# A change to a kernel

A Trainium2 kernel in raw Bass. Each change is traced through the code before it is run; then its result is given, and at the end why.

## The inputs

From the reference program:

~~~python
kernel_name = 'mk_flamingo_gated_d1_seqx_r2_793fd1'
~~~

The reference program's inputs, by name, type and shape:

~~~text
x: float32 [4, 1024, 1024]
ctx_1024: float32 [4, 1024, 512]
g_xattn: float32 [1]
g_ffn: float32 [1]
L0_xattn_in_proj_w: float32 [1024, 512]
L0_xattn_conv_w: float32 [1024, 4]
L0_xattn_conv_b: float32 [1024]
L0_xattn_x_proj_w: float32 [64, 1024]
L0_xattn_dt_proj_w: float32 [1024, 32]
L0_xattn_dt_proj_b: float32 [1024]
L0_xattn_A_log: float32 [1024, 16]
L0_xattn_D: float32 [1024]
L0_ffn_gate_w: float32 [32, 1024]
L0_ffn_gate_bias: float32 [32]
L0_ffn_w1: float32 [32, 1024, 512]
L0_ffn_w2: float32 [32, 512, 1024]
L0_ffn_w3: float32 [32, 1024, 512]
L0_ffn_shared_gate: float32 [1024, 1024]
L0_ffn_shared_up: float32 [1024, 1024]
L0_ffn_shared_down: float32 [1024, 1024]
~~~

## The kernel

This version passes the check below. Parts that the changes do not touch are left out, as marked.

~~~python
from contextlib import ExitStack
import concourse.bass as bass
from concourse import mybir
P = 128
B, L, DM = 4, 1024, 512
DI, NST, DR, DC = 1024, 16, 32, 4
H, F, FS = 1024, 512, 1024
NE, TOPK, NG, TG = 32, 4, 4, 2
CAP = 2 * (2 * 512 * TOPK // NE)
NT = B * L
SCALE, EPS = 2.0, 1e-5
ET = DI // P
KD = DM // P
KH = H // P
# ... lines 15 to 17 left out
HB = 512
# ... lines 19 to 23 left out
TB = 32
NC = L // TB
GN = 4
NH = NST // 2
BAND = 8
ROW = NC * NH
SKEW = 2 * BAND * ROW + ROW
# ... lines 31 to 37 left out
def after(eng, sem, value):
    if isinstance(value, int):
        if value > 0:
            eng.wait_ge(sem, value)
    else:
        assert value.min_val > 0
        eng.wait_ge(sem, value)
# ... lines 45 to 61 left out
class Steps:
    def __init__(self, eng, sem, per):
        self.eng, self.sem, self.per, self.n, self.turn = eng, sem, per, 0, 0
# ... lines 65 to 70 left out
    def then(self, ins, gate=None):
# ... lines 72 to 74 left out
        if gate is not None:
            self.eng.sem_inc(gate, 1)
def inverse_root(st, dve, y, var, tmp):
    st.then(dve.tensor_scalar(tmp[:, 0:1], var, EPS, None, ALU.add))
    st.then(dve.tensor_scalar(tmp[:, 1:2].bitcast(I32), tmp[:, 0:1].bitcast(I32), 1, None, ALU.arith_shift_right))
    st.then(dve.tensor_scalar(y.bitcast(I32), tmp[:, 1:2].bitcast(I32), -1.0, float(0x5F3759DF), ALU.mult, ALU.add))
    for _ in range(NEWTON):
        st.then(dve.scalar_tensor_tensor(out=tmp[:, 1:2], in0=y, scalar=y, in1=tmp[:, 0:1], op0=ALU.mult, op1=ALU.mult))
        st.then(dve.tensor_scalar(tmp[:, 1:2], tmp[:, 1:2], -0.5, 1.5, ALU.mult, ALU.add))
        st.then(dve.tensor_tensor(y, y, tmp[:, 1:2], ALU.mult))
def inverse_roots(st, dve, y, var, tmp):
    st.then(dve.tensor_scalar(tmp[:, 0, :], var, EPS, None, ALU.add))
    st.then(dve.tensor_scalar(tmp[:, 1, :].bitcast(I32), tmp[:, 0, :].bitcast(I32), 1, None, ALU.arith_shift_right))
    st.then(dve.tensor_scalar(y.bitcast(I32), tmp[:, 1, :].bitcast(I32), -1.0, float(0x5F3759DF), ALU.mult, ALU.add))
    for _ in range(NEWTON):
        st.then(dve.tensor_tensor(tmp[:, 1, :], y, y, ALU.mult))
        st.then(dve.tensor_tensor(tmp[:, 1, :], tmp[:, 1, :], tmp[:, 0, :], ALU.mult))
        st.then(dve.tensor_scalar(tmp[:, 1, :], tmp[:, 1, :], -0.5, 1.5, ALU.mult, ALU.add))
        st.then(dve.tensor_tensor(y, y, tmp[:, 1, :], ALU.mult))
def mamba_inputs(nc, io, dr):
# ... lines 95 to 102 stand in the diff
        conv_w = sb("conv_w", [P, ET, DC])
        conv_b = sb("conv_b", [P, ET])
        dt_b = sb("dt_b", [P, ET])
        a_neg = sb("a_neg", [P, ET, NST + 1])
        ident = sb("ident1", [P, P])
        ctxT = sb("ctxT", [P, 2, KD, L])
        u = sb("u", [P, 2, ET, L])
        xd = sb("xd", [DR + 2 * NST, L])
        xds = sb("xd_split", [P, L], F32R)
        ebuf = sb("ebuf", [P, SR, L])
        rbuf = sb("rbuf", [P, SR, L])
# ... lines 114 to 127 stand in the diff
        psV = ctx.enter_context(nc.psum_tensor("psV", [P, L], F32))
        psW = ctx.enter_context(nc.psum_tensor("psD", [P, L], F32))
        psD = psW[0:DR + 2 * NST]
        vT = psV[:].rearrange("p (t c) -> p t c", c=P)
        s_w = sem("p1_weights")
        s_first = sem("p1_first_operands")
        s_w2 = sem("p1_in_proj_rest")
        s_ctx = sem("p1_ctx_loaded")
        s_psx = sem("p1_in_projected")
        s_cv = sem("p1_conv_steps")
        s_conv = sem("p1_conv_done")
        s_u = sem("p1_u_ready")
        s_xp = sem("p1_xproj_done")
        s_xd = sem("p1_xd_ready")
        s_xdhi = sem("p1_xd_heads")
# ... lines 143 to 149 stand in the diff
        s_exp = sem("p1_exp_done")
        s_ln = sem("p1_ln_done")
        s_cs = sem("p1_correction_steps")
        s_cor = sem("p1_correction")
        s_lc = sem("p1_log1p")
        s_dl = sem("p1_delta")
        s_du = sem("p1_du")
        s_dutr = sem("p1_du_transposed")
        s_duhi = sem("p1_du_heads")
        s_dulo = sem("p1_du_rests")
# ... lines 160 to 177 stand in the diff
        s_btz = sem("p1_b_bands_zero")
        s_zero = sem("p1_zero")
        s_a = sem("p1_a")
# ... lines 181 to 184 left out
        def steps(body):
            for s in range(Q + DUT + 1):
                body(s)
# ... lines 188 to 195 stand in the diff
            return u[:, (q // ET) % 2, q % ET, start:start + size]
        def times_u(eng, q):
# ... lines 198 to 211 stand in the diff
            ctx_src = io["ctxT"].rearrange("b (k p) l -> b p k l", p=P)
            sp.dma_start(w_in[:, :, 0:HB], w_src[:, :, 0:HB]).then_inc(s_first, 16)
            sp.dma_start(ctxT[:, 0, :, 0:HB], ctx_src[0][:, :, 0:HB]).then_inc(s_first, 16)
            for dst, src in ((w_x[:], io["w_x"].rearrange("(t p) k -> p t k", p=P)),
                             *((w_dt[k * DR:(k + 1) * DR], io["w_dt"]) for k in range(P // DR)),
                             (conv_w[:], io["conv_w"].rearrange("(t p) k -> p t k", p=P)),
                             (conv_b[:], io["conv_b"]), (dt_b[:], io["dt_b"]),
                             (a_neg[:], io["a_log_d"].rearrange("(t p) k -> p t k", p=P)), (ident[:], io["ident"])):
                sp.dma_start(dst, src).then_inc(s_w, 16)
            sp.dma_start(ctxT[:, 0, :, HB:L], ctx_src[0][:, :, HB:L]).then_inc(s_ctx, 16)
# ... lines 222 to 233 stand in the diff
            def store_u(q):
                sp.wait_ge(s_u, q + 1)
                sp.dma_start(dr["u"][q], u_at(q)).then_inc(s_ust[q % (2 * ET)], 16)
# ... lines 237 to 287 stand in the diff
            sp.wait_ge(s_ast, 16)
            sp.wait_ge(s_cst, 16 * B)
            sp.wait_ge(s_btst, 4 * P // TB * 16 * B)
            for s in s_ust:
# ... lines 292 to 302 stand in the diff
                    pe.wait_ge(s_ctx, b * 16 + 16)
                if q == 0 and hb == 1:
                    pe.wait_ge(s_ctx, 16)
                if q == HB // P and hb == 0:
                    pe.wait_ge(s_w2, 16)
                if hb == 0:
                    after(pe, s_conv, q - 1)
                for k in range(KD):
                    mm = pe.matmul(psX[q % 2][:, hb * HB:(hb + 1) * HB], w_in[:, k, et * P:(et + 1) * P],
                                   ctxT[:, b % 2, k, hb * HB:(hb + 1) * HB], start=(k == 0), stop=(k == KD - 1))
                if hb:
                    mm.then_inc(s_psx, 1)
            def dt_proj(q):
                et = q % ET
                if et == 0:
                    pe.wait_ge(s_xdhi, 2 * (q // ET + 1))
# ... lines 319 to 335 stand in the diff
                pe.wait_ge(s_u, q + 1)
                if q % ET == 0:
                    after(pe, s_xd, q // ET)
                    after(pe, s_xdlo, 2 * (q // ET))
                for hb in range(2):
# ... lines 341 to 388 stand in the diff
        @block.scalar
        def _(act):
            act.wait_ge(s_w, 16 * 10)
            act.activation(w_dts[:], w_dt, ACT.Copy).then_inc(s_wdhi, 1)
            act.activation(a_neg[:, :, 0:NST], a_neg[:, :, 0:NST], ACT.Exp).then_inc(s_a, 1)
            def low_rank(b):
# ... lines 395 to 397 left out
                after(act, s_dt, b * ET)
                for k in range(2):
                    act.activation(xds[k * DR:(k + 1) * DR, :], psD[0:DR, :], ACT.Copy).then_inc(s_xdhi, 1)
# ... lines 401 to 421 stand in the diff
                after(act, s_dulo, q)
                act.activation(duT[:, 0], du_bank(q), ACT.Copy).then_inc(s_duhi, 1)
            def softplus(q):
                et = q % ET
# ... lines 426 to 436 stand in the diff
                    act.wait_ge(s_abs, q + 1)
                    for e in (q - 1, q):
                        act.activation(ebuf[:, e % SR, :], ebuf[:, e % SR, :], ACT.Exp, scale=-1.0).then_inc(s_exp, 1)
            def log_pair(q):
                if q % 2:
                    act.wait_ge(s_exp, q + 1)
                    after(act, s_dl, q - SR + 1)
# ... lines 444 to 460 stand in the diff
        @block.vector
        def _(dve):
            dve.memset(zero[:], 0.0).then_inc(s_zero, 1)
# ... lines 464 to 486 stand in the diff
                dve.wait_ge(s_psx, q + 1)
                after(dve, s_ust[q % (2 * ET)], (q // (2 * ET)) * 16)
                after(dve, s_du, q - 2 * ET + 1)
                cv.start(q)
                cv.then(dve.tensor_scalar(u_at(q), px[:, :], conv_w[:, et, DC - 1:DC], conv_b[:, et:et + 1],
                                          ALU.mult, ALU.add))
                for k in range(1, DC):
                    ins = dve.scalar_tensor_tensor(out=u_at(q, k, L - k), in0=px[:, 0:L - k],
                                                   scalar=conv_w[:, et, DC - 1 - k:DC - k], in1=u_at(q, k, L - k),
                                                   op0=ALU.mult, op1=ALU.add)
                    if k < DC - 1:
                        cv.then(ins)
                    else:
                        ins.then_inc(s_conv, 1)
                cv.end()
            def correction(q):
# ... lines 503 to 506 left out
                cs.then(dve.tensor_scalar(cbuf[:], ebuf[:, q % SR, :], 1.0, 1.0, ALU.add, ALU.subtract))
                dve.tensor_tensor(ebuf[:, q % SR, :], ebuf[:, q % SR, :], cbuf[:], ALU.subtract).then_inc(s_cor, 1)
            def du_rest(q):
# ... lines 510 to 520 stand in the diff
                    dve.tensor_tensor(xds[(2 + k) * DR:(3 + k) * DR, :], psD[0:DR, :], f32(xds[0:DR, :]),
                                      ALU.subtract).then_inc(s_xdlo, 1)
# ... lines 523 to 535 stand in the diff
                    dve.wait_ge(s_w, 16 * 10)
                    dve.wait_ge(s_wdhi, 1)
# ... lines 538 to 553 stand in the diff
            def delta(q):
                e = q % SR
# ... lines 556 to 565 stand in the diff
    with ExitStack() as ctx:
        sb = lambda name, shape, dt=F32: ctx.enter_context(nc.sbuf_tensor(name, shape, dt))
        sem = Semaphores(nc, ctx)
        NU = B * ET
        SETS = NU * NST
        PARTS = 4
        CP = NC // PARTS
        HR = 4
        AHEAD, BEHIND = 3, 6
        GATED, SKIPPED = 1, 6
        ident = sb("ident2", [P, P])
        skip = sb("skip", [P, P])
        gate = sb("gate2", [P, 1])
        m = sb("m", [P, 2, TB, NC, NH], F32R)
        duT = sb("du_taps", [P, NC, P], F32R)
        c = sb("c", [P, NST, L])
        ad = sb("ad", [P, 2, NST + 1])
        dl = sb("dl", [P, 2, L])
        dbu = sb("dbu", [P, 2, GN, L])
        h = sb("h", [P, HR, L])
        aux = sb("aux", [P, ET, P])
        da = [ctx.enter_context(nc.psum_tensor(f"da{i}", [P, L], F32)) for i in range(2)]
        psb = ctx.enter_context(nc.psum_tensor("psb", [P, CP, TB, GN], F32))
        psy = ctx.enter_context(nc.psum_tensor("psy", [P, ET, P], F32))
# ... lines 590 to 595 left out
        s_cl = [sem(f"p2_c_loaded{n}") for n in range(NST)]
# ... lines 597 to 611 left out
        def units(body):
            for i in range(NU):
                for n in range(NST):
                    body(i, n, i * NST + n)
        @block.sync
        def _(sp):
# ... lines 618 to 621 left out
            def load_du(i, r):
                after(sp, s_mm, (i - 1) * NST + NST - PARTS + r + 1 if i else 0)
                for part in range(2):
                    for twin in range(2):
                        sp.dma_start(f32(duT[part * 2 * TB + twin:(part + 1) * 2 * TB:2, r * CP:(r + 1) * CP, :]),
                                     dr["duT"][i, twin][:, r * CP:(r + 1) * CP, :]).then_inc(s_du[r], 16)
            def load_m(b, half):
                if b:
                    sp.wait_ge(s_mm, (b * ET - 1) * NST + (half + 1) * NH)
                else:
                    sp.wait_ge(s_zero, 2)
                for part in range(2):
                    for a in range(TB // BAND):
                        band = dr["bT"][b, part, half]
# ... lines 636 to 645 left out
            def load_silu(i):
                sp.wait_ge(s_skip, i + 1)
                sp.dma_start(aux[:], dr["szT"][i]).then_inc(s_szl, 16)
# ... lines 649 to 693 left out
        def _(act):
            act.dma_start(gate[:], io["g_x"].partition_broadcast(P)).then_inc(s_c, 16)
            act.dma_start(ident[:], io["ident"]).then_inc(s_c, 16)
            act.wait_ge(s_c, 32)
            act.activation(gate[:], gate[:], ACT.Tanh).then_inc(s_gate, 1)
            def copy_input(k):
# ... lines 700 to 704 left out
                act.activation(dbu[:, g % 2].rearrange("p n (t c) -> p n t c", c=NC)[:, :, :, r * CP:(r + 1) * CP],
                               psb[:].rearrange("p c t n -> p n t c"), ACT.Copy).then_inc(s_ev, 1)
            def unit(i, n, k):
# ... lines 708 to 710 left out
                act.activation(da[k % 2][:, :], dl[:, i % 2, :], ACT.Exp, scale=ad[:, i % 2, n:n + 1]).then_inc(s_da, 1)
                copy_input(k + AHEAD)
                if n == 2:
                    after(act, s_skip, i)
                    act.activation(skip[:], ident[:], ACT.Copy, scale=ad[:, i % 2, NST:NST + 1]).then_inc(s_sk, 1)
# ... lines 716 to 719 left out
        def _(dve):
            dve.memset(f32(m[:, 0]), 0.0).then_inc(s_zero, 1)
            def gate_tile(i):
                dve.wait_ge(s_szl, i * 16 + 16)
                dve.wait_ge(s_ys, i * NST + NST)
                dve.scalar_tensor_tensor(out=aux[:], in0=psy[:], scalar=gate[:, 0:1], in1=aux[:],
                                         op0=ALU.mult, op1=ALU.mult).then_inc(s_gated, 1)
            def unit(i, n, k):
# ... lines 728 to 730 left out
                dve.tensor_tensor_scan(h[:, k % HR, :], da[k % 2][:, :], dbu[:, (k // GN) % 2, k % GN, :], 0.0, ALU.mult,
                                       ALU.add).then_inc(s_scan, 1)
# ... lines 733 to 747 left out
        def _(pe):
            pe.wait_ge(s_c, 32)
            def multiply_b(k):
# ... lines 751 to 753 left out
                if k % (ET * NST) in (0, NH):
                    pe.wait_ge(s_m[k % (ET * NST) // NH], (i // ET + 1) * 2 * TB // BAND * 16)
                after(pe, s_ev, k)
                for j in range(CP):
                    mm = pe.matmul(psb[:, j], duT[:, r * CP + j, :], m[:, g // 2, :, r * CP + j, g % 2 * GN:(g % 2 + 1) * GN], start=True, stop=True)
                mm.then_inc(s_mm, 1)
            def add_state(k):
# ... lines 761 to 764 left out
                for t in range(ET):
                    mm = pe.matmul(psy[:, t, :], h[:, k % HR, t * P:(t + 1) * P], ident[:], is_transpose=True,
                                   start=(n == 0 and t % 4 == 0), stop=(n == NST - 1 and t % 4 == 3))
                mm.then_inc(s_ys, 1)
# ... lines 769 to 771 left out
                if 0 <= n - SKIPPED < ET // 2:
                    for t in (2 * (n - SKIPPED), 2 * (n - SKIPPED) + 1):
                        mm = pe.matmul(psy[:, t, :], ut[:, t * P:(t + 1) * P], skip[:], start=False, stop=False)
                    if n == SKIPPED + ET // 2 - 1:
                        mm.then_inc(s_skip, 1)
# ... lines 777 to 781 left out
def shared_pass(nc, io, dr, part, slots, weights, out=None):
    route = part == 0
    with ExitStack() as ctx:
        nm = lambda name: f"{name}_s{part}"
        sb = lambda name, shape, dt=F32: ctx.enter_context(nc.sbuf_tensor(nm(name), shape, dt))
        ps = lambda name, shape: ctx.enter_context(nc.psum_tensor(nm(name), shape, F32))
        named = Semaphores(nc, ctx)
        sem = lambda name: named(nm(name))
# ... lines 790 to 794 left out
        ident = sb("ident", [P, P])
# ... lines 796 to 802 left out
        if route:
            psX = ps("psXT", [P, 2, 4, P])
# ... lines 805 to 811 left out
            bias = sb("bias", [P, NE])
# ... lines 813 to 818 left out
            stats, mv, root, rstd = sb("stats", [P, 12]), sb("mv", [P, 2]), sb("root", [P, 2]), sb("rstd", [P, 1])
# ... lines 820 to 944 left out
        if route:
            @block.gpsimd
            def _(pool):
# ... lines 948 to 951 left out
                def add_x(j, par):
                    pool.wait_ge(s_x[par], j * 32 + 32)
                    pool.tensor_tensor(xt[:, par, :], xt[:, par, :], xin[:, par, :], ALU.add).then_inc(s_add, 1)
# ... lines 955 to 958 left out
                def pair(j):
                    for par in range(2):
# ... lines 961 to 963 left out
                        if not (isinstance(j, int) and j == 0):
                            pool.wait_ge(s_sct[par], j * 16 * TOPK)
                            pool.tensor_tensor(tok[:, par:par + 1], tok[:, par:par + 1], step[:], ALU.add).then_inc(s_tok, 1)
# ... lines 967 to 976 left out
        else:
            @block.gpsimd
            def _(pool):
# ... lines 980 to 982 left out
                def pair(j):
                    for par in range(2):
                        t = j * 2 + par
                        after(pool, s_sum, (t - 2) * SUMS + TOPK if not isinstance(t, int) or t >= 2 else 0)
                        pool.tensor_copy(si[:, par, :], slots[:, bass.ds(t * TOPK, TOPK)]).then_inc(s_si, 1)
# ... lines 988 to 995 left out
        def _(pe):
# ... lines 997 to 999 left out
            def x_transpose(t, par):
                pe.wait_ge(s_xn, t + 1)
                after(pe, s_xlo, 2 * t)
                for k in range(KH):
                    mm = pe.transpose(psX[:, k // 4, k % 4, :], xn[:, par, k * P:(k + 1) * P], ident[:])
                mm.then_inc(s_xtr, 1)
            def product(dst, lhs, rhs, done):
                for n, (l, r) in enumerate(zip(lhs, rhs)):
                    pe.matmul(dst, l[0], r[0], start=(n == 0), stop=False)
                    pe.matmul(dst, l[0], r[1], start=False, stop=False)
                    mm = pe.matmul(dst, l[1], r[0], start=False, stop=(n == len(lhs) - 1))
                if done is not None:
                    mm.then_inc(done, 1)
# ... lines 1013 to 1022 left out
            def pair(j):
                for par in range(2):
# ... lines 1025 to 1033 left out
                    if route:
                        after(pe, s_posr, t)
                        for k in range(KH):
                            mm = pe.matmul(psR[:, 0:NE], xTf[:, par, k, :], gw[:, k, :], start=(k == 0), stop=(k == KH - 1))
                        mm.then_inc(s_lg, 1)
# ... lines 1039 to 1056 left out
            def h_transpose(t):
                pe.wait_ge(s_h, t + 1)
                after(pe, s_hlo, t)
                for k in range(KF):
                    mm = pe.transpose(psH[:, k, :], sg[:, k * P:(k + 1) * P], ident[:])
                mm.then_inc(s_htr, 1)
# ... lines 1063 to 1068 left out
        def _(act):
            act.wait_ge(s_c, 16 * NCONST)
            act.activation(gate[:], gate[:], ACT.Tanh).then_inc(s_tanh, 1)
            def x_head(t, par, j):
# ... lines 1073 to 1075 left out
                for hb in range(2):
                    ks = slice(4 * hb, 4 * hb + 4)
                    act.activation(xT[:, par, 0, ks, :], psX[:, hb], ACT.Copy).then_inc(s_xhi, 1)
                    act.activation(xTf[:, par, ks, :], psX[:, hb], ACT.Copy).then_inc(s_xhi, 1)
            def pair(j):
                for par in range(2):
# ... lines 1082 to 1084 left out
                    if route:
# ... lines 1086 to 1088 left out
                        act.activation(th[:], psR[:, 0:NE], ACT.Tanh, scale=0.5).then_inc(s_th, 1)
# ... lines 1090 to 1093 left out
                    act.activation(sg[:], psG[:], ACT.Silu).then_inc(s_sg, 1)
                    if route and not last:
                        x_head(t + 1, 1 - par, j + par)
            def h_head(t):
                act.wait_ge(s_htr, t + 1)
                after(act, s_d, t)
                act.activation(hT[:, 0], psH[:], ACT.Copy).then_inc(s_hhi, 1)
            def scaled_out(t, j, par):
                act.wait_ge(s_d, t + 1)
                after(act, s_acst[par], j * 16)
                act.activation(ac[:, par, :], psO[:], ACT.Copy, scale=gate[:, 0:1]).then_inc(s_ac, 1)
            if route:
                x_head(0, 0, 0)
            for m in range(3):
                for half in range(2):
                    act.wait_ge(s_raw[m % 2][half], 16 * (m // 2 + 1))
                    act.activation(wsp[:, m, 0, halves[half]], raw[:, m % 2, halves[half]], ACT.Copy).then_inc(s_whi, 1)
# ... lines 1111 to 1252 left out
def experts(nc, io, dr):
    with ExitStack() as ctx:
        sb = lambda name, shape, dt=F32: ctx.enter_context(nc.sbuf_tensor(name, shape, dt))
        ps = lambda name, shape: ctx.enter_context(nc.psum_tensor(name, shape, F32))
        sem = Semaphores(nc, ctx)
# ... lines 1258 to 1262 left out
        ident = sb("ident4", [P, P])
# ... lines 1264 to 1367 left out
        def _(pe):
            pe.wait_ge(s_c, 16)
            def transpose_round(kind, t, hb, n, bank, e):
# ... lines 1371 to 1376 left out
                for k in range(4):
                    mm = pe.transpose(psT[bank][:, k, :], src[:, k * P:(k + 1) * P], ident[:])
                mm.then_inc(s_tr, 1)
            def product(dst, lhs, rhs, done, ks, ready=None):
                for k in ks:
# ... lines 1382 to 1386 left out
                    mm = pe.matmul(dst, l[1], r[0], start=False, stop=(k == len(lhs) - 1))
# ... lines 1388 to 1530 left out
    dr = {k: dt("scratch_" + k, s) for k, s in dict(
        a=(ET, P, NST + 1), x1=(TT, P, H), gated=(B, L, H), u=(B * ET, P, L), dl=(B * ET, P, L), szT=(B * ET, P, ET, P),
        c=(B, NST, L), xn=(NT, H), acc=(TT, P, H), ob=(NE * CAP, H)).items()}
# ... lines 1534 to 1543 left out
def kernel(x, ctx_1024, g_xattn, g_ffn, L0_xattn_in_proj_w, L0_xattn_conv_w, L0_xattn_conv_b, L0_xattn_x_proj_w,
# ... lines 1545 to 1551 left out
    arrays = dict(
# ... lines 1553 to 1556 left out
        ident=np.eye(P, dtype=np.float32), tri=np.triu(np.ones((P, P), np.float32), 1),
# ... lines 1558 to 1562 left out
    io = {k: nc.dram_tensor("in_" + k, a.shape, mybir.dt.from_np(a.dtype), kind="ExternalInput").ap()
# ... lines 1564 to 1568 left out
~~~

## The check

Each version is built for the chip and then run in the instruction-level simulator with its race detector on. The run must end, and the outputs must be finite and agree with the reference within bounds. A version can fail by a data race, a semaphore race, a deadlock, NaN or inf, wrong values, a read of memory that it has not written, or a refusal by the build. The simulator fills memory that was never written with NaN and refuses most reads of bytes that still belong to an earlier tile.

## Change 1, to the kernel above

~~~diff
--- before.py
+++ after.py
@@ -95,8 +95,17 @@
     with ExitStack() as ctx:
         sb = lambda name, shape, dt=F32: ctx.enter_context(nc.sbuf_tensor(name, shape, dt))
         sem = Semaphores(nc, ctx)
-        Q, SR, ZG = B * ET, 4, 4
-        USILU, XP, ZS, SZT, DT, LOG, DUT = 1, 2, ZG, ZG + 1, ET + 2, ET + 4, ET + 6
+        Q, SR, ZG, ZR = B * ET, 4, 2, 4
+        USILU, XP, DT, LOG, DUT = 1, 1, ET + 2, ET + 4, ET + 6
+        def z_steps(g):
+            if g < ET:
+                a = 1 + 3 * (g // 2) + g % 2
+                return (a, a), (a + 1, a + 1)
+            a = 13 + (g - ET) * 5 // 2
+            return (a, a + 1), (a + 2, a + 3)
+        counted = {ZG * g + i: (z_steps(g)[0][i], z_steps(g)[1][i]) for g in range(Q // ZG) for i in range(ZG)}
+        z_counted = [[k for k in range(Q) if counted[k][0] == s] for s in range(Q + DUT + 1)]
+        z_gated = [[k for k in range(Q) if counted[k][1] == s] for s in range(Q + DUT + 1)]
         w_in = sb("w_in", [P, KD, DI])
         w_x = sb("w_x", [P, ET, DR + 2 * NST])
         w_dts = sb("w_dt_split", [P, DI], F32R)
@@ -114,14 +123,13 @@
         lbuf = sb("lbuf", [P, SR, L])
         cbuf = sb("cbuf", [P, L])
         w_dt = cbuf[:, 0:DI]
-        xs = sb("xs", [P, L])
-        xz = sb("xz", [P, 2, L])
-        szT = sb("szT", [P, ET, P])
+        xz = sb("xz", [P, ZR, L])
         duT = sb("duT", [P, 2, ET, P], F32R)
         bT = sb("bT", [P, 2, 2, ET, NH], F32R)
+        bF = sb("bF", [P, ET, NST])
         zero = sb("zero1", [P, ROW])
         stats = sb("stats", [P, 12])
-        mv = sb("mv", [P, ZG, 2])
+        mv = sb("mv", [P, 2, ZG, 2])
         rstd = sb("rstd", [P, 2, 2, ZG])
         root = sb("root", [P, 2, ZG])
         psX = [ctx.enter_context(nc.psum_tensor(f"psX{i}", [P, L], F32)) for i in range(2)]
@@ -143,7 +151,6 @@
         s_xdlo = sem("p1_xd_rests")
         s_wdhi = sem("p1_dt_weight_heads")
         s_wdlo = sem("p1_dt_weight_rests")
-        s_relu = sem("p1_relu_done")
         s_cst = sem("p1_c_stored")
         s_dt = sem("p1_step_sizes")
         s_abs = sem("p1_abs_done")
@@ -160,18 +167,18 @@
         s_dust = [sem(f"p1_du_stored{i}") for i in range(2)]
         s_st = [sem(f"p1_delta_stored{i}") for i in range(SR)]
         s_ust = [sem(f"p1_u_stored{i}") for i in range(2 * ET)]
-        s_xs = sem("p1_x_loaded_for_stats")
         s_bn = sem("p1_bn_stats")
         s_fence = sem("p1_dve_gate")
         s_mv = sem("p1_mean_and_variance")
         s_rt = sem("p1_root_steps")
         s_z = sem("p1_z_scales")
-        s_xz = [sem(f"p1_xz_loaded{i}") for i in range(2)]
+        s_xz = [sem(f"p1_x_loaded{i}") for i in range(ZR)]
         s_sz = sem("p1_gate")
         s_sztr = sem("p1_gate_transposed")
         s_szev = sem("p1_gate_copied")
-        s_szst = sem("p1_gate_stored")
+        s_szst = [sem(f"p1_gate_stored{i}") for i in range(ZR)]
         s_bttr = sem("p1_b_transposed")
+        s_bf = sem("p1_b_copied")
         s_bthi = sem("p1_b_heads")
         s_btlo = sem("p1_b_rests")
         s_btst = sem("p1_b_stored")
@@ -188,8 +195,6 @@
         def on_tile(s, lag, do):
             if 0 <= s - lag < Q:
                 do(s - lag)
-        def passed(s, lag):
-            return min(max(s - lag + 1, 0), Q)
         def batch_at(s, et):
             return s // ET - 1 if s % ET == et and 0 < s // ET <= B else None
         def u_at(q, start=0, size=L):
@@ -198,14 +203,10 @@
             eng.wait_ge(s_dl, q + 1)
             eng.tensor_tensor(ebuf[:, q % SR, :], rbuf[:, q % SR, :], u_at(q), ALU.mult).then_inc(s_du, 1)
         tail = lambda q: q >= Q - LOG
-        late = lambda q: q >= Q - ET
+        drain = lambda s: s >= Q
         def du_bank(q):
-            bank = psX[q % 2] if q + DUT >= Q else psV
+            bank = psX[q % 2] if drain(q + DUT) else psV
             return bank[:].rearrange("p (t c) -> p t c", c=P)
-        def dt_bank(q):
-            return psW if late(q) and q % 2 else psV
-        def b_before(s):
-            return min(max((s - 4) // ET, 0), B)
         @block.sync
         def _(sp):
             w_src = io["w_in"].rearrange("(k p) e -> p k e", p=P)
@@ -222,12 +223,9 @@
             sp.dma_start(w_in[:, :, HB:DI], w_src[:, :, HB:DI]).then_inc(s_w2, 16)
             def x_tile(q):
                 return io["x"][q // ET, (q % ET) * P:(q % ET + 1) * P, :]
-            def load_stats(q):
-                after(sp, s_bn, q)
-                sp.dma_start(xs[:], x_tile(q)).then_inc(s_xs, 16)
-            def load_z(q):
-                after(sp, s_sztr, q - 1)
-                sp.dma_start(xz[:, q % 2, :], x_tile(q)).then_inc(s_xz[q % 2], 16)
+            def load_x(k):
+                after(sp, s_szst[k % ZR], (k // ZR) * 16)
+                sp.dma_start(xz[:, k % ZR, :], x_tile(k)).then_inc(s_xz[k % ZR], 16)
             def load_ctx(b):
                 after(sp, s_psx, (b - 1) * ET)
                 sp.dma_start(ctxT[:, b % 2], ctx_src[b]).then_inc(s_ctx, 16)
@@ -237,51 +235,54 @@
             def store_c(b):
                 sp.wait_ge(s_xd, b + 1)
                 sp.dma_start(dr["c"][b], xd[DR + NST:DR + 2 * NST, :]).then_inc(s_cst, 16)
-            def store_b(b):
-                sp.wait_ge(s_bthi, b + 1)
-                sp.wait_ge(s_btlo, b + 1)
-                if b == 0:
-                    sp.wait_ge(s_btz, 16)
-                for part in range(2):
-                    for twin in range(2):
-                        for k in range(P // TB):
-                            band = dr["bT"][b, part]
-                            diagonal = bass.AP(band.tensor, band.offset + twin * BAND * ROW + k * ET * NH,
-                                               [[SKEW, TB], [TB * SKEW, 2], [1, ET * NH]])
-                            sp.dma_start(diagonal, f32(bT[k::P // TB, part]).rearrange("t h j n -> t h (j n)"))\
-                                .then_inc(s_btst, 16)
+            def store_b(b, part, twin):
+                if part == 0 and twin == 0:
+                    sp.wait_ge(s_bthi, b + 1)
+                    sp.wait_ge(s_btlo, b + 1)
+                    sp.wait_ge(s_btz, 16 * (b + 1))
+                for k in range(P // TB):
+                    band = dr["bT"][b, part]
+                    diagonal = bass.AP(band.tensor, band.offset + twin * BAND * ROW + k * ET * NH,
+                                       [[SKEW, TB], [TB * SKEW, 2], [1, ET * NH]])
+                    sp.dma_start(diagonal, f32(bT[k::P // TB, part]).rearrange("t h j n -> t h (j n)")).then_inc(s_btst, 16)
             def store_delta(q):
                 sp.wait_ge(s_dl, q + 1)
                 sp.dma_start(dr["dl"][q], rbuf[:, q % SR, :]).then_inc(s_st[q % SR], 16)
-            def store_gate(q):
-                sp.wait_ge(s_szev, q + 1)
-                sp.dma_start(dr["szT"][q], szT[:]).then_inc(s_szst, 16)
+            def store_gate(k):
+                sp.wait_ge(s_szev, k + 1)
+                sp.dma_start(dr["szT"][k].rearrange("p t c -> p (t c)"), xz[:, k % ZR, :]).then_inc(s_szst[k % ZR], 16)
             def store_du(q):
                 for part, ready in ((0, s_duhi), (1, s_dulo)):
                     sp.wait_ge(ready, q + 1)
                     sp.dma_start(dr["duT"][q, part].rearrange("t (k j) e -> (t k) j e", j=ET), f32(duT[:, part]))\
                         .then_inc(s_dust[part], 16)
-            def clear_b():
+            def clear_b(b):
                 sp.wait_ge(s_zero, 1)
-                bands = dr["bT"].rearrange("b c h z -> (b c h z)").rearrange("(p r z) -> p r z", p=P, z=ROW)
+                bands = dr["bT"][b].rearrange("c h z -> (c h z)").rearrange("(p r z) -> p r z", p=P, z=ROW)
                 sp.dma_start(bands, zero[:].unsqueeze(1).to_broadcast([P, bands.shape[1], ROW])).then_inc(s_btz, 16)
             def step(s):
-                on_tile(s, 0, load_stats)
-                if s == 3:
-                    clear_b()
-                on_tile(s, DUT, store_du)
+                on_tile(s, LOG + 1, store_delta)
+                for g in range(2, Q // ZG):
+                    if z_steps(g)[0][0] - 1 == s:
+                        for i in range(ZG):
+                            load_x(ZG * g + i)
                 if s % ET == 1 and s // ET + 1 < B:
                     load_ctx(s // ET + 1)
+                if s % ET == 3 and s // ET < B:
+                    clear_b(s // ET)
+                on_tile(s, DUT, store_du)
                 on_tile(s, XP, store_u)
-                on_tile(s, LOG + 1, store_delta)
-                b = batch_at(s, 3)
+                b = batch_at(s, 2)
                 if b is not None:
                     store_c(b)
-                b = batch_at(s, 4)
-                if b is not None:
-                    store_b(b)
-                on_tile(s, ZS - 1, load_z)
-                on_tile(s, SZT, store_gate)
+                for i in range(4):
+                    b = batch_at(s, 4 + i)
+                    if b is not None:
+                        store_b(b, i // 2, i % 2)
+                for k in z_gated[s]:
+                    store_gate(k)
+            for k in range(2 * ZG):
+                load_x(k)
             steps(step)
             sp.wait_ge(s_a2, 1)
             sp.dma_start(dr["a"].rearrange("t p n -> p t n"), a_neg[:]).then_inc(s_ast, 16)
@@ -292,11 +293,18 @@
                 sp.wait_ge(s, 16 * B // 2)
             for s in s_st:
                 sp.wait_ge(s, 16 * Q // SR)
-            for s in (*s_dust, s_szst):
+            for s in s_dust:
                 sp.wait_ge(s, 16 * Q)
+            for s in s_szst:
+                sp.wait_ge(s, 16 * Q // ZR)
         @block.tensor
         def _(pe):
             pe.wait_ge(s_first, 32)
+            readers = []
+            def take_v(*then):
+                for sem_, n in readers:
+                    pe.wait_ge(sem_, n)
+                readers[:] = then
             def in_proj(q, hb):
                 b, et = q // ET, q % ET
                 if et == 0 and hb == 0 and b:
@@ -319,17 +327,9 @@
                     pe.wait_ge(s_xdlo, 2 * (q // ET + 1))
                 if q == 0:
                     pe.wait_ge(s_wdlo, 2)
-                if dt_bank(q) is psV:
-                    after(pe, s_duhi, min(passed(q + DT, DUT), Q - DUT))
-                    after(pe, s_dulo, min(passed(q + DT, DUT), Q - DUT))
-                    after(pe, s_szev, passed(q + DT - 1, SZT))
-                    after(pe, s_bthi, b_before(q + DT))
-                    after(pe, s_btlo, b_before(q + DT))
-                else:
-                    pe.wait_ge(s_xd, B)
-                after(pe, s_abs, q - 1 if late(q) and q > Q - ET else q)
+                take_v((s_abs, q + 1))
                 for hb in range(2):
-                    mm = pe.matmul(dt_bank(q)[:, hb * HB:(hb + 1) * HB], w_dts[:, et * P:(et + 1) * P],
+                    mm = pe.matmul(psV[:, hb * HB:(hb + 1) * HB], w_dts[:, et * P:(et + 1) * P],
                                    xds[:, hb * HB:(hb + 1) * HB], start=True, stop=True)
                 mm.then_inc(s_dt, 1)
             def x_proj(q):
@@ -341,48 +341,50 @@
                     mm = pe.matmul(psD[:, hb * HB:(hb + 1) * HB], w_x[:, q % ET, :], u_at(q, hb * HB, HB),
                                    start=(q % ET == 0), stop=(q % ET == ET - 1))
                 mm.then_inc(s_xp, 1)
-            def gate_transpose(q):
-                pe.wait_ge(s_sz, q + 1)
-                after(pe, s_szev, q)
-                after(pe, s_abs, passed(q + SZT, DT))
-                after(pe, s_relu, passed(q + SZT, DT) - (Q - ET))
-                after(pe, s_bthi, b_before(q + SZT))
-                after(pe, s_btlo, b_before(q + SZT))
+            def gate_transpose(k):
+                pe.wait_ge(s_sz, k + 1)
+                take_v((s_szev, k + 1))
                 for t in range(ET):
-                    mm = pe.transpose(vT[:, t, :], xz[:, q % 2, t * P:(t + 1) * P], ident[:])
+                    mm = pe.transpose(vT[:, t, :], xz[:, k % ZR, t * P:(t + 1) * P], ident[:])
                 mm.then_inc(s_sztr, 1)
             def b_transpose(b):
                 pe.wait_ge(s_xd, b + 1)
-                after(pe, s_szev, passed((b + 1) * ET + 3, SZT))
-                after(pe, s_abs, passed((b + 1) * ET + 3, DT))
-                after(pe, s_relu, passed((b + 1) * ET + 3, DT) - (Q - ET))
+                take_v((s_bf, b + 1))
                 for t in range(ET):
                     mm = pe.transpose(vT[:, t, 0:NST], xd[DR:DR + NST, t::ET], ident[DR:DR + NST, DR:DR + NST])
                 mm.then_inc(s_bttr, 1)
             def du_transpose(q):
                 pe.wait_ge(s_du, q + 1)
-                if q + DUT < Q:
-                    after(pe, s_szev, passed(q + DUT - 1, SZT))
-                    after(pe, s_abs, passed(q + DUT - 1, DT))
-                    after(pe, s_bthi, b_before(q + DUT))
-                    after(pe, s_btlo, b_before(q + DUT))
+                if not drain(q + DUT):
+                    take_v((s_dulo, q + 1))
                 else:
-                    pe.wait_ge(s_conv, Q)
-                    pe.wait_ge(s_duhi, q - 1)
-                    pe.wait_ge(s_dulo, q - 1)
+                    pe.wait_ge(s_conv, Q - 1 + q % 2)
+                    if drain(q + DUT - 2):
+                        pe.wait_ge(s_dulo, q - 1)
                 for t in range(ET):
                     mm = pe.transpose(du_bank(q)[:, t, :], ebuf[:, q % SR, t::ET], ident[:])
                 mm.then_inc(s_dutr, 1)
             def step(s):
                 if s == 1:
                     pe.wait_ge(s_w, 16 * 10)
-                on_tile(s, DUT, du_transpose)
-                on_tile(s, 0, lambda q: in_proj(q, 0))
-                on_tile(s, DT, dt_proj)
-                on_tile(s, 0, lambda q: in_proj(q, 1))
-                on_tile(s, SZT, gate_transpose)
+                if drain(s):
+                    on_tile(s, DT, dt_proj)
+                    on_tile(s, DUT, du_transpose)
+                else:
+                    on_tile(s, DUT, du_transpose)
+                    on_tile(s, 0, lambda q: in_proj(q, 0))
+                    on_tile(s, DT, dt_proj)
+                    if s < DT:
+                        for k in z_gated[s][:1]:
+                            gate_transpose(k)
+                    on_tile(s, 0, lambda q: in_proj(q, 1))
+                if s >= DT:
+                    for k in z_gated[s][:1]:
+                        gate_transpose(k)
                 on_tile(s, XP, x_proj)
-                b = batch_at(s, 3)
+                for k in z_gated[s][1:]:
+                    gate_transpose(k)
+                b = batch_at(s, 2)
                 if b is not None:
                     b_transpose(b)
             steps(step)
@@ -401,21 +403,22 @@
                 act.activation(xd[:, :], psD, ACT.Copy).then_inc(s_xd, 1)
             def b_head(b):
                 act.wait_ge(s_bttr, b + 1)
+                after(act, s_btlo, b)
+                act.activation(bF[:], vT[:, :, 0:NST], ACT.Copy).then_inc(s_bf, 1)
+                act.wait_ge(s_bf, b + 1)
                 after(act, s_btst, b * 4 * P // TB * 16)
-                act.activation(bT[:, 0], vT[:, :, 0:NST].rearrange("p j (h n) -> p h j n", n=NH), ACT.Copy).then_inc(s_bthi, 1)
+                act.activation(bT[:, 0], bF[:].rearrange("p j (h n) -> p h j n", n=NH), ACT.Copy).then_inc(s_bthi, 1)
             def u_silu(q):
                 act.wait_ge(s_conv, q + 1)
                 act.activation(u_at(q), u_at(q), ACT.Silu).then_inc(s_u, 1)
-            def z_silu(q):
-                et, par = q % ZG, (q // ZG) % 2
-                act.wait_ge(s_z, q // ZG + 1)
-                act.wait_ge(s_xz[q % 2], (q // 2) * 16 + 16)
-                act.activation(xz[:, q % 2, :], xz[:, q % 2, :], ACT.Silu, bias=rstd[:, par, 1, et:et + 1],
-                               scale=rstd[:, par, 0, et:et + 1]).then_inc(s_sz, 1)
-            def gate_copy(q):
-                act.wait_ge(s_sztr, q + 1)
-                after(act, s_szst, q * 16)
-                act.activation(szT[:], vT, ACT.Copy).then_inc(s_szev, 1)
+            def z_silu(k):
+                i, par = k % ZG, (k // ZG) % 2
+                act.wait_ge(s_z, k // ZG + 1)
+                act.activation(xz[:, k % ZR, :], xz[:, k % ZR, :], ACT.Silu, bias=rstd[:, par, 1, i:i + 1],
+                               scale=rstd[:, par, 0, i:i + 1]).then_inc(s_sz, 1)
+            def gate_copy(k):
+                act.wait_ge(s_sztr, k + 1)
+                act.activation(xz[:, k % ZR, :], psV[:, :], ACT.Copy).then_inc(s_szev, 1)
             def du_head(q):
                 act.wait_ge(s_dutr, q + 1)
                 after(act, s_dust[0], q * 16)
@@ -426,11 +429,8 @@
                 act.wait_ge(s_dt, q + 1)
                 after(act, s_st[q % SR], (q // SR) * 16)
                 after(act, s_dutr, q - SR + 1)
-                if not late(q):
-                    act.activation(rbuf[:, q % SR, :], psV[:, :], ACT.Relu, bias=dt_b[:, et:et + 1])
-                else:
-                    act.wait_ge(s_relu, q + 1 - (Q - ET))
-                act.activation(ebuf[:, q % SR, :], dt_bank(q)[:, :], ACT.Abs, bias=dt_b[:, et:et + 1]).then_inc(s_abs, 1)
+                act.activation(rbuf[:, q % SR, :], psV[:, :], ACT.Relu, bias=dt_b[:, et:et + 1])
+                act.activation(ebuf[:, q % SR, :], psV[:, :], ACT.Abs, bias=dt_b[:, et:et + 1]).then_inc(s_abs, 1)
             def exp_pair(q):
                 if q % 2:
                     act.preload_act_table_set("natural_log_exp_and_others")
@@ -444,17 +444,32 @@
                     for e in (q - 1, q):
                         act.activation(lbuf[:, e % SR, :], ebuf[:, e % SR, :], ACT.Ln, bias=1.0).then_inc(s_ln, 1)
             def step(s):
-                on_tile(s, DUT, du_head)
-                on_tile(s, DT + 1, log_pair)
-                on_tile(s, USILU, u_silu)
-                on_tile(s, ZS, z_silu)
-                b = batch_at(s, 2)
+                b = batch_at(s, 1)
                 if b is not None:
                     low_rank(b)
-                on_tile(s, DT, softplus)
+                if drain(s):
+                    on_tile(s, DT + 1, log_pair)
+                    on_tile(s, USILU, u_silu)
+                    on_tile(s, DT, softplus)
+                    on_tile(s, DUT, du_head)
+                else:
+                    on_tile(s, DUT, du_head)
+                    on_tile(s, DT + 1, log_pair)
+                    if s < DT:
+                        for k in z_gated[s]:
+                            z_silu(k)
+                        for k in z_gated[s][:1]:
+                            gate_copy(k)
+                    on_tile(s, USILU, u_silu)
+                if s >= DT:
+                    for k in z_gated[s]:
+                        z_silu(k)
+                if not drain(s):
+                    on_tile(s, DT, softplus)
                 on_tile(s, DT, exp_pair)
-                on_tile(s, SZT, gate_copy)
-                b = batch_at(s, 3)
+                for k in z_gated[s][0 if s >= DT else 1:]:
+                    gate_copy(k)
+                b = batch_at(s, 2)
                 if b is not None:
                     b_head(b)
             steps(step)
@@ -464,23 +479,23 @@
             cv = Steps(dve, s_cv, DC - 1)
             cs = Steps(dve, s_cs, 1)
             rt = Steps(dve, s_rt, 3 + 4 * NEWTON)
-            def gate_stats(q):
-                dve.wait_ge(s_xs, q * 16 + 16)
-                after(dve, s_mv, q)
-                dve.bn_stats(stats[:, 0:6], xs[:, 0:HB])
-                dve.bn_stats(stats[:, 6:12], xs[:, HB:L]).then_inc(s_bn, 1)
-                dve.wait_ge(s_bn, q + 1)
+            def gate_stats(k):
+                i, par = k % ZG, (k // ZG) % 2
+                dve.wait_ge(s_xz[k % ZR], (k // ZR) * 16 + 16)
+                after(dve, s_mv, k)
+                dve.bn_stats(stats[:, 0:6], xz[:, k % ZR, 0:HB])
+                dve.bn_stats(stats[:, 6:12], xz[:, k % ZR, HB:L]).then_inc(s_bn, 1)
+                dve.wait_ge(s_bn, k + 1)
                 dve.sem_inc(s_fence, 1)
-                if q % ZG == 0:
-                    after(dve, s_z, q // ZG)
-                dve.bn_aggr(mv[:, q % ZG, :], stats[:, :]).then_inc(s_mv, 1)
+                after(dve, s_z, k // ZG - 1)
+                dve.bn_aggr(mv[:, par, i, :], stats[:, :]).then_inc(s_mv, 1)
             def gate_scales(g):
                 rt.start(g)
                 dve.wait_ge(s_mv, g * ZG + ZG)
                 after(dve, s_sz, (g - 1) * ZG)
-                inverse_roots(rt, dve, rstd[:, g % 2, 0, :], mv[:, :, 1], root)
+                inverse_roots(rt, dve, rstd[:, g % 2, 0, :], mv[:, g % 2, :, 1], root)
                 rt.end()
-                dve.scalar_tensor_tensor(out=rstd[:, g % 2, 1, :], in0=mv[:, :, 0], scalar=-1.0,
+                dve.scalar_tensor_tensor(out=rstd[:, g % 2, 1, :], in0=mv[:, g % 2, :, 0], scalar=-1.0,
                                          in1=rstd[:, g % 2, 0, :], op0=ALU.mult, op1=ALU.mult).then_inc(s_z, 1)
             def convolve(q):
                 et, px = q % ET, psX[q % 2]
@@ -510,11 +525,11 @@
                 dve.wait_ge(s_duhi, q + 1)
                 after(dve, s_dust[1], q * 16)
                 dve.tensor_tensor(duT[:, 1], du_bank(q), f32(duT[:, 0]), ALU.subtract).then_inc(s_dulo, 1)
-            def relu(q):
-                dve.wait_ge(s_dt, q + 1)
-                after(dve, s_st[q % SR], (q // SR) * 16)
-                dve.tensor_scalar(rbuf[:, q % SR, :], dt_bank(q)[:, :], dt_b[:, q % ET:q % ET + 1], 0.0, ALU.add,
-                                  ALU.max).then_inc(s_relu, 1)
+            def delta_sum(q):
+                e = q % SR
+                dve.wait_ge(s_lc, q + 1)
+                dve.tensor_tensor(rbuf[:, e, :], rbuf[:, e, :], lbuf[:, e, :], ALU.add).then_inc(s_dl, 1)
+                times_u(dve, q)
             def xd_rest(b):
                 dve.wait_ge(s_xd, b + 1)
                 for k in range(2):
@@ -523,13 +538,11 @@
             def b_rest(b):
                 dve.wait_ge(s_bthi, b + 1)
                 after(dve, s_btst, b * 4 * P // TB * 16)
-                dve.tensor_tensor(bT[:, 1], vT[:, :, 0:NST].rearrange("p j (h n) -> p h j n", n=NH), f32(bT[:, 0]),
+                dve.tensor_tensor(bT[:, 1], bF[:].rearrange("p j (h n) -> p h j n", n=NH), f32(bT[:, 0]),
                                   ALU.subtract).then_inc(s_btlo, 1)
             def step(s):
-                on_tile(s, DUT, du_rest)
-                on_tile(s, 0, gate_stats)
-                if s % ZG == ZG - 1 and s < Q:
-                    gate_scales(s // ZG)
+                if not drain(s):
+                    on_tile(s, DUT, du_rest)
                 if s == 0:
                     dve.wait_ge(s_a, 1)
                     dve.tensor_scalar(a_neg[:, :, 0:NST], a_neg[:, :, 0:NST], -1.0, None, ALU.mult).then_inc(s_a2, 1)
@@ -538,16 +551,22 @@
                     for k in (1, 3):
                         dve.tensor_tensor(w_dts[k * DR:(k + 1) * DR], w_dt[k * DR:(k + 1) * DR],
                                           f32(w_dts[k * DR:(k + 1) * DR]), ALU.subtract).then_inc(s_wdlo, 1)
-                b = batch_at(s, 2)
+                b = batch_at(s, 1)
                 if b is not None:
                     xd_rest(b)
-                on_tile(s, DT, lambda q: relu(q) if late(q) else None)
-                on_tile(s, LOG, correction)
-                on_tile(s, LOG + 1, lambda q: times_u(dve, q) if tail(q) else None)
-                on_tile(s, 0, convolve)
                 b = batch_at(s, 3)
                 if b is not None:
                     b_rest(b)
+                if drain(s):
+                    on_tile(s, LOG + 1, lambda q: delta_sum(q) if tail(q) else None)
+                on_tile(s, LOG, correction)
+                if drain(s):
+                    on_tile(s, DUT, du_rest)
+                for k in z_counted[s]:
+                    gate_stats(k)
+                    if k % ZG == ZG - 1:
+                        gate_scales(k // ZG)
+                on_tile(s, 0, convolve)
             steps(step)
         @block.gpsimd
         def _(pool):
@@ -556,10 +575,9 @@
                 pool.wait_ge(s_ln, q + 1)
                 pool.wait_ge(s_cor, q + 1)
                 pool.tensor_tensor(lbuf[:, e, :], lbuf[:, e, :], ebuf[:, e, :], ALU.add).then_inc(s_lc, 1)
-                pool.wait_ge(s_lc, q + 1)
-                after(pool, s_relu, q + 1 - (Q - ET))
-                pool.tensor_tensor(rbuf[:, e, :], rbuf[:, e, :], lbuf[:, e, :], ALU.add).then_inc(s_dl, 1)
                 if not tail(q):
+                    pool.wait_ge(s_lc, q + 1)
+                    pool.tensor_tensor(rbuf[:, e, :], rbuf[:, e, :], lbuf[:, e, :], ALU.add).then_inc(s_dl, 1)
                     times_u(pool, q)
             steps(lambda s: on_tile(s, LOG, delta))
 def selective_scan(nc, io, dr):
~~~

### Trace

1. The hunks in order.
- Constants: `ZG` 4→2, `ZR=4`, `XP` 2→1, and `z_steps`, `z_counted`, `z_gated`. `DT=10, LOG=12, DUT=14` stay, with ET=8, Q=32 and steps 0..46.
- Buffers: `xs` and `szT` go, `xz` grows to 4 slots, `bF` is new, and `mv`, `rstd`, `root` are reshaped.
- Semaphores: `s_relu` and `s_xs` go. `s_xz` and `s_szst` become lists of four, and `s_bf` is new.
- Helpers: `passed`, `late`, `dt_bank`, `b_before` go, and `drain` is new.
- SP: `load_x`, `store_b` in four pieces, per-batch `clear_b`, in-place `store_gate`, new order.
- PE: `take_v` guards `psV`; new order, with `b_transpose` at `batch_at(s, 2)`.
- ACT: `bF` copy, gate copied back into `xz`, `low_rank` at `batch_at(s, 1)` and first in the step.
- DVE: `delta_sum`, `b_rest` from `bF`, new order.
- Pool: the second add only when `not tail(q)`.

2. Space. Bytes per partition: w_in 16384, w_x 2048, w_dts 4096, conv_w, conv_b and dt_b 192, a_neg 544, ident 512, ctxT 32768, u 65536, xd and xds 8192, ebuf, rbuf and lbuf 49152, cbuf 4096, xz 16384, duT 8192, bT 1024, bF 512, zero 1024, and small ones 128. The sum is 210784. The Trainium skill (SBUF) gives about 208 KiB usable, which is 212992. The printed buffers fit. The removed xs+szT (8192) pay for the larger xz, so growth is about the 512 of `bF`.

3. Gate ring. Groups 0..7 are counted at 1,2,4,5,7,8,10,11 and gated one step later. Group 8 is counted at 13,14 and gated at 15,16; group 15 is counted at 30,31 and gated at 32,33. Does `load_x` outrun its stores on SP? k=4,5 load at step 3 and need `s_szst[0]`, `s_szst[1]` ≥16, whose stores are issued at step 2. k=16,17 load at step 12 and need gates 12,13, stored at 11. k=30,31 load at step 29 and need gates 26,27, stored at 27,28. Each store precedes its load.

4. The in-place chain on `xz`: `z_silu` lost its `s_xz` wait. `s_z` follows `s_mv`, which follows `s_bn`, and `bn_stats` follows `dve.wait_ge(s_xz[k % ZR], ...)`. The load and the stats reads are thus ordered before the Silu. `gate_copy` waits on `s_sztr`, so the PE read is over before the overwrite. `store_gate` waits on `s_szev`.

5. `clear_b`. Clear 0 is issued at step 3 and clear 1 at step 11. At step 12 `store_b(0,0,0)` waits `s_btz` ≥16. Can clear 1 supply part of that count? The Trainium skill (DMA) warns that two in-flight DMAs sharing a semaphore may do so. The kernel that passes has the same shape in `s_ctx`: the batch-0 remainder and `load_ctx(1)` are both issued on SP, while PE waits `s_ctx` ≥16 for the first and no printed line waits between the two. That shows the check's tolerance for one issuing queue, not a hardware guarantee. The point stays a smaller risk. The region size divides: 4·32·4352 = 557056 elements, /128 = 4352 = 17·256.

6. `bF` is written by ACT after `after(act, s_btlo, b)`, and `act.wait_ge(s_bf, b + 1)` precedes the head read. `b_rest` waits on `s_bthi`. The PE release of `psV` is `(s_bf, b+1)`, correct because `vT` is now read only by the `bF` copy.

7. Moved `low_rank`. For b=0, s=9: x_proj(7) is issued at PE step 8, and `after(act, s_dt, 0)` waits for nothing. For b=1, `batch_at(17, 1)` gives 17//8−1 = 1. ACT's step 17 therefore opens with `low_rank(1)`, which holds `after(act, s_dt, b * ET)`, that is `s_dt` ≥8. The eighth increment comes from `dt_proj(7)`, at step 7+10 = 17. Can PE reach it while ACT stands there?

8. PE step 17 (`drain(17)` is false) runs `du_transpose(3)`, `in_proj(17, 0)`, then `dt_proj(7)`. `du_transpose(3)` runs because 17−14 = 3. Its branch is `take_v((s_dulo, q + 1))`, which leaves `readers = [(s_dulo, 4)]`. `dt_proj(7)` then calls `take_v((s_abs, q + 1))`, which first waits `s_dulo` ≥4. Nothing between the two uses `take_v`, since `in_proj` writes `psX`.

9. Who gives the fourth `s_dulo`? Only `du_rest` increments it, one per tile. `du_rest(3)` is first in DVE step 17 and holds `dve.wait_ge(s_duhi, q + 1)`, that is `s_duhi` ≥4. Only `du_head` increments `s_duhi`. `du_head(3)` is in ACT step 17: `on_tile(s, DUT, du_head)` in the else branch, after the `low_rank` call. The ACT queue issues in order, so it cannot pass the blocked wait.

10. The cycle is therefore ACT `low_rank(1)` → PE `dt_proj(7)` → DVE `du_rest(3)` → ACT `du_head(3)` → ACT `low_rank(1)`. Could `s_dt` reach 8 otherwise? Only dt_proj's `mm.then_inc(s_dt, 1)` feeds it, and tiles 0..6 give 7. Lines 395 to 397 of `low_rank` are left out, but they stand before the printed wait and cannot remove it. In the earlier version `low_rank(1)` ran at step 18, after `du_head(3)` at 17, so this cycle was absent.

11. Earlier blocks on the way to step 17: `u_silu(s)` has lag 1, so ACT step s waits on conv(s−1). PE `x_proj(s−1)` waits `s_u` ≥s, fed in that same ACT step. At step 9, ACT's `low_rank(0)` needs x_proj(7) from PE step 8. PE's step 9 x_proj(8) needs `s_xd` ≥1 and `s_xdlo` ≥2, given by ACT and DVE at step 9. At step 10, `dt_proj(0)` needs `s_xdhi` ≥2, already given. No block shows before 17.

12. Drain branches, briefly. `softplus` precedes `du_head` on ACT and `dt_proj` precedes `du_transpose` on PE, and the last tiles use `psX` after `s_conv`. The tail's `rbuf` add moves to DVE behind `s_lc`. These lie beyond the blocked step.

13. Weighing: the cycle at step 17 is fixed by program order and counts, so it occurs on every schedule. The shared `s_btz` wait at SP step 12 is met earlier but is only possible, and `s_ctx` shows the check accepting that shape. The forecast is a deadlock, with ACT held on `s_dt` ≥8 while the count stays at 7.

Verdict before the run: it deadlocks (chance of passing: 4 in 100).

### Result

The version failed with a semaphore race.

~~~text
SemaphoreRace: PE (I-582) waits for semaphore $103 p1_ctx_loaded >= 16, which can be met by SP (I-64) (incremented it to 16) and also by SP (I-70) (incremented it to 32): on hardware the wait may pass after either.
~~~

## Trying a fix

PE's `s_ctx` wait for 16 in `in_proj(0, 1)` should count SP's batch-0 remainder, I-64. I-70, which raises the count to 32, is `load_ctx(1)`. Its `after(sp, s_psx, (b - 1) * ET)` gives 0, so it waits for nothing. Earlier, `load_stats(1)` first waited `s_bn` >= 1, behind an x load on the same rings as I-64. The change replaced it with unwaited `load_x` calls, so I-70 follows neither the wait nor I-64's increments. A repair must order each context load after the previous batch's PE wait; `s_psx` >= (b - 1) * ET + 1 does so for all three loads. Trace steps 7 to 10 also hold: `low_rank(1)` ahead of `du_head(3)` closes a cycle, so the patch puts `du_head` first outside the drain.

~~~diff
--- before.py
+++ after.py
@@ -228,5 +228,5 @@
                 sp.dma_start(xz[:, k % ZR, :], x_tile(k)).then_inc(s_xz[k % ZR], 16)
             def load_ctx(b):
-                after(sp, s_psx, (b - 1) * ET)
+                after(sp, s_psx, (b - 1) * ET + 1)
                 sp.dma_start(ctxT[:, b % 2], ctx_src[b]).then_inc(s_ctx, 16)
             def store_u(q):
@@ -445,4 +445,6 @@
                         act.activation(lbuf[:, e % SR, :], ebuf[:, e % SR, :], ACT.Ln, bias=1.0).then_inc(s_ln, 1)
             def step(s):
+                if not drain(s):
+                    on_tile(s, DUT, du_head)
                 b = batch_at(s, 1)
                 if b is not None:
@@ -454,5 +456,4 @@
                     on_tile(s, DUT, du_head)
                 else:
-                    on_tile(s, DUT, du_head)
                     on_tile(s, DT + 1, log_pair)
                     if s < DT:
~~~

SP steps 1, 9 and 17 now wait for `s_psx` 1, 9 and 17, which PE gives at steps 0, 8 and 16 after its own `s_ctx` waits, so no cycle arises. At step 17 `du_head(3)` releases `du_rest(3)`, then `dt_proj(7)` brings `s_dt` to 8 for `low_rank(1)`. Step 33 keeps its order and its bank is free. Remaining risks are `s_btz`, ordered only through later x loads on the same rings, and left-out waits. A pass is likelier than not. Chance of passing: 75 in 100.

The patched version passed the check.

The patched version passed, but was not run on a chip. That bears out the `s_ctx` race; no run tested the `du_head` move alone. The patch cures the race. At batches 2 and 3 the extra tile is more order than needed, since gates stored earlier already prove the previous context load landed. So the try's "must" is too strict: a context load may also be ordered after the increments of the load before it, without waiting for PE's wait. `s_btz` is not ordered "only through later x loads": `load_x(8)` also waits for a gate store issued after clear 0.

## Why change 1 failed

By the Trainium skill (DMA), two DMAs in flight must not share a semaphore when a wait needs only one of them. Engines finish independently, so increments of both can add up to 16, and the chip could then multiply stale `ctxT` columns (not run). Strongly ordered increments alone do not prevent that. Before the change, SP also waited for `s_bn` >= 1 ahead of `load_ctx(1)`, and so for an x load whose increments follow those of the batch-0 remainder on each of the same 16 engines. For the cycle the rule is program order: a queue cannot pass its own blocked wait.

The trace in hindsight. Step 5 met the faulty pair and closed it wrongly: "no printed line waits between the two". That was never checked against the removed `load_stats`, whose `after(sp, s_bn, q)` stood before `load_ctx` in step 1. Listing SP's queue before and after the change would have shown the lost wait. Step 13 repeated the error by citing `s_ctx` as an accepted shape.

The suspicion about `s_btz` closes otherwise. `load_x(8)` in SP's step 6 needs two stores on `s_szst[0]`, the second issued in SP's step 5, after clear 0 of its step 3 and before clear 1 of its step 11. The patched version keeps those lines and passed.

The cycle of steps 7 to 10 survives a recount as a second fault, though no run met it: the race lies at PE step 0, far earlier, and the patched version removes both together.

To carry over. When a change deletes or moves DMA loads together with their waits, list the issuing queue again and check each pair of DMAs that share a semaphore: if a wait needs only the first, something must still order the second after that wait or after the landing of the first.
